# A change to a kernel

A Trainium2 kernel in raw Bass. Each change is traced through the code before it is run; then its result is given, and at the end why.

## The inputs

From the reference program:

~~~python
kernel_name = 'mk_macaron_d1_jaxref_r8_b28879'
_drawn_inputs = setup_inputs
def setup_inputs(seed: int=0):
    np.random.seed(seed)
    _w = jnp.asarray
    def _L0_attn_setup():
        import jax, jax.numpy as jnp
        import numpy as np
        D_MODEL = 256
        D_HEAD = 128
        N_HEADS = 16
        D_LATENT = 64
        B = 2
        S = 256
        key = jax.random.key(seed)
        ks = jax.random.split(key, 6)
        sc = 0.02
        return {'x': jax.random.normal(ks[0], (B, S, D_MODEL), jnp.float32), 'W_down': jax.random.normal(ks[1], (D_LATENT, D_MODEL), jnp.float32) * sc, 'W_uk': jax.random.normal(ks[2], (N_HEADS * D_HEAD, D_LATENT), jnp.float32) * sc, 'W_uv': jax.random.normal(ks[3], (N_HEADS * D_HEAD, D_LATENT), jnp.float32) * sc, 'W_q': jax.random.normal(ks[4], (N_HEADS * D_HEAD, D_MODEL), jnp.float32) * sc, 'W_o': jax.random.normal(ks[5], (D_MODEL, N_HEADS * D_HEAD), jnp.float32) * sc}
    _L0_attn_in = _L0_attn_setup()
    def _L0_ffn_setup():
        import jax, jax.numpy as jnp
        import numpy as np
        import math
        NUM_EXPERTS = 12
        TOP_K = 2
        CAP_FACTOR = 1.25
        key = jax.random.key(seed)
        k0, k1, k2, k3, k4 = jax.random.split(key, 5)
        B, S, H, F = (4, 512, 256, 32)
        hidden_states = jax.random.normal(k0, (B, S, H), jnp.float32)
        gate_w = jax.random.normal(k1, (NUM_EXPERTS, H), jnp.float32) * 0.02
        w1 = jax.random.normal(k2, (NUM_EXPERTS, F, H), jnp.float32) * 0.02
        w2 = jax.random.normal(k3, (NUM_EXPERTS, H, F), jnp.float32) * 0.02
        w3 = jax.random.normal(k4, (NUM_EXPERTS, F, H), jnp.float32) * 0.02
        return dict(hidden_states=hidden_states, gate_w=gate_w, w1=w1, w2=w2, w3=w3)
    _L0_ffn_in = _L0_ffn_setup()
    _d = {'L0_attn_x': _L0_attn_in['x'], 'L0_attn_W_down': _L0_attn_in['W_down'], 'L0_attn_W_uk': _L0_attn_in['W_uk'], 'L0_attn_W_uv': _L0_attn_in['W_uv'], 'L0_attn_W_q': _L0_attn_in['W_q'], 'L0_attn_W_o': _L0_attn_in['W_o'], 'L0_ffn_gate_w': _L0_ffn_in['gate_w'], 'L0_ffn_w1': _L0_ffn_in['w1'], 'L0_ffn_w2': _L0_ffn_in['w2'], 'L0_ffn_w3': _L0_ffn_in['w3']}
    _x0 = _d['L0_attn_x']
    _d['L0_attn_x'] = jax.random.normal(jax.random.fold_in(jax.random.key(seed), 1), (2, 512, 256), dtype=_x0.dtype)
    del _x0
    return _d
def setup_inputs(seed=0):
    import zlib
    import numpy as np
    out = dict(_drawn_inputs(seed))
    spreads = {}
    factors = {'L0_attn_W_down': 7.206,
     'L0_attn_W_uk': 8.0,
     'L0_attn_W_uv': 6.324,
     'L0_attn_W_q': 8.0,
     'L0_attn_W_o': 6.436,
     'L0_ffn_gate_w': 8.0,
     'L0_ffn_w1': 8.0,
     'L0_ffn_w2': 8.0,
     'L0_ffn_w3': 8.0}
    for name, (base, spread) in spreads.items():
        noise = np.random.default_rng([zlib.crc32(name.encode()), seed]).standard_normal(out[name].shape)
        drawn = base * np.exp(spread * noise) if base else spread * noise
        out[name] = jnp.asarray(drawn.astype(out[name].dtype))
    for name, factor in factors.items():
        out[name] = (out[name] * factor).astype(out[name].dtype)
    return out
~~~

## The kernel

This version passes the check below. Parts that the changes do not touch are left out, as marked.

~~~python
import concourse.bass as bass
from concourse import mybir
from contextlib import ExitStack
def bass_macaron_moe_mla_moe(
    nc: bass.Bass,
    x_in: bass.AP,
    W_down: bass.AP,
    W_uk: bass.AP,
    W_uv: bass.AP,
    W_q: bass.AP,
    W_o: bass.AP,
    gate_w: bass.AP,
    w1: bass.AP,
    w2: bass.AP,
    w3: bass.AP,
    out: bass.AP,
):
    F32 = mybir.dt.float32
    BF16 = mybir.dt.bfloat16
    FP16 = mybir.dt.float16
    I32 = mybir.dt.int32
    ALU = mybir.AluOpType
    ACT = mybir.ActivationFunctionType
    AX = mybir.AxisListType
    P = 128
    B, SEQ, D = x_in.shape
    T = B * SEQ
    NB = T // P
    SB = SEQ // P
    DC = D // P
    HALF = T // 2
    HB = HALF // P
    E, F, _ = w1.shape
    EF = E * F
    FC = EF // P
    EPC = P // F
    CAP = -(-T * 5 // (E * 4))
    LAT = W_down.shape[0]
    H = W_uk.shape[0] // P
    NP = H // 2
    SCALE = 1.0 / float(P) ** 0.5
    EPS = 1e-5
    HUGE = 1.5e38
    HEAD_UNITS = [[(0, 2, 0), (0, 0, 3 * P)], [(0, 3, 0)], [(0, 1, 0), (1, 1, 2 * P)],
                  [(1, 2, 0), (1, 0, 3 * P)], [(1, 3, 0)]]
    HU = len(HEAD_UNITS)
    UNITS = 2 * HU
    LAST_UNIT = [2, 4]
    SCORE_BANK = [0, 1, 7, 2, 0, 1, 2, 0, 1, 7]
    HELD_BY = [-3, -2, -1, -4, 0, 1, 3, 4, 5, None]
    CTX_T_BANK = [(0, 7), (1, 2)]
    OUT_BANK = [3, 4]
    x_d = x_in.rearrange("b s d -> (b s) d").rearrange("(n p) d -> p n d", p=P)
    out_d = out.rearrange("b s d -> (b s) d").rearrange("(n p) d -> p n d", p=P)
    ctx = ExitStack()
    with ctx:
        def sb(name, shape, dt):
            return ctx.enter_context(nc.sbuf_tensor(name, shape, dt))
        def sem(name):
            return ctx.enter_context(nc.semaphore(name))
        ident = sb("ident", [P, P], F32)
        identb = sb("identb", [P, P], BF16)
# ... lines 63 to 68 left out
        X = sb("X", [P, NB, D], F32)
# ... lines 70 to 75 left out
        ve = sb("ve", [P, NB], F32)
        std = sb("std", [P, NB], F32)
        rstd = sb("rstd", [P, NB], F32)
        ffn_buf = sb("ffn_buf", [P, 4, T], F32)
        g = ffn_buf[:, 0:FC, :]
        h1c = ffn_buf[:, FC, :].rearrange("p (b n) -> p b n", b=2)
        hT_hi = sb("hT_hi", [P, FC, T], BF16)
        hT_lo = sb("hT_lo", [P, FC, T], BF16)
        lg = sb("lg", [P, NB, E], F32)
        eq = sb("eq", [P, NB, E], F32)
        tb = sb("tb", [P, NB, E], F32)
        cp = sb("cp", [P, NB, E], F32)
        l2 = sb("l2", [P, NB, E], F32)
        top = sb("top", [P, 2, NB], F32)
# ... lines 90 to 94 left out
        rw = sb("rw", [P, 2, NB], F32)
        chosen = sb("chosen", [P, 2, NB, E], BF16)
        kept = sb("kept", [P, 2, NB, E], F32)
        wgt = sb("wgt", [P, NB, E], F32)
        wgt_hl = sb("wgt_hl", [P, NB, 2, E], BF16)
        wgtT = sb("wgtT", [2 * E, T], BF16)
        w1n = sb("w1n", [P, FC, D], F32)
        w3n = sb("w3n", [P, FC, D], F32)
        w2n = sb("w2n", [P, DC, EF], F32)
        gaten = sb("gaten", [E, D], F32)
        wdn = sb("wdn", [LAT, D], F32)
        gateT = sb("gateT", [P, DC, E], F32)
        gate_rest = sb("gate_rest", [P, DC, E], F32)
        gate_parts = sb("gate_parts", [P, DC, 3, E], BF16)
        w1T = [sb("w1T_hi", [P, DC, EF], BF16), sb("w1T_lo", [P, DC, EF], BF16)]
        w3T = [sb("w3T_hi", [P, DC, EF], BF16), sb("w3T_lo", [P, DC, EF], BF16)]
        w2T = [sb("w2T_hi", [P, FC, D], BF16), sb("w2T_lo", [P, FC, D], BF16)]
        wdT = [sb("wdT_hi", [P, DC, 2, LAT], BF16), sb("wdT_lo", [P, DC, 2, LAT], BF16)]
        wuk = sb("wuk", [P, H, LAT], F32)
        wuv = sb("wuv", [P, H, LAT], F32)
        wqo = sb("wqo", [P, 2, H * D], F32)
        wq = wqo[:, 0, :].rearrange("p (h d) -> p h d", h=H)
        wo = wqo[:, 1, :].rearrange("p (c n) -> p c n", c=DC)
        uc = wqo[:, :, :].rearrange("p a n -> p (a n)").bitcast(BF16).rearrange("p (h t) -> p h t", h=H)
        woT_buf = sb("woT_buf", [P, 2, H * D], BF16)
        woT = [woT_buf[:, part, :].rearrange("p (h d) -> p h d", h=H) for part in range(2)]
        c_hi = woT_buf[:, :, :].rearrange("p a n -> p (a n)").rearrange("p (n c) -> p n c", n=NB)
        wuv_hl = [sb("wuv_hi", [P, H, LAT], BF16), sb("wuv_lo", [P, H, LAT], BF16)]
        c_lo = ffn_buf[:, :, :].rearrange("p a n -> p (a n)").bitcast(BF16).rearrange("p (n c) -> p n c", n=NB)
        Mq = [sb("Mq_hi", [P, DC, H, LAT], BF16), sb("Mq_lo", [P, DC, H, LAT], BF16)]
        Nv = [sb("Nv_hi", [P, NP, D], BF16), sb("Nv_lo", [P, NP, D], BF16)]
        latT_hi = sb("latT_hi", [P, T], BF16)
        latT_lo = sb("latT_lo", [P, T], BF16)
        lat = sb("lat", [P, NB, 2 * LAT + 1], BF16)
        stage = sb("stage", [P, 2, 2, T], BF16)
        prob = sb("prob", [P, 2, SEQ], F32)
        pT_hi = sb("pT_hi", [P, 2, SEQ], FP16)
        pT_lo = sb("pT_lo", [P, 2, SEQ], FP16)
        nmax = sb("nmax", [P, UNITS, 2], F32)
        rsum = sb("rsum", [P, B, SB], F32)
        craw = sb("craw", [P, B, SB, LAT], F32)
        cst = sb("cst", [P, B, SB, LAT], F32)
        bank = [ctx.enter_context(nc.psum_tensor(f"bank{i}", [P, 512], F32)) for i in range(8)]
# ... lines 138 to 166 left out
        x_added = [sem(f"x_added{i}") for i in range(3)]
# ... lines 168 to 186 left out
        u_hi = sem("u_hi")
        u_lo = sem("u_lo")
        u_moved = [sem(f"u_moved{t}") for t in range(2)]
# ... lines 190 to 196 left out
        rsum_ready = sem("rsum_ready")
        ctx_free = sem("ctx_free")
        cst_ready = sem("cst_ready")
        chi_ready = sem("chi_ready")
        clo_ready = sem("clo_ready")
        chi_last = sem("chi_last")
        clo_last = sem("clo_last")
        cT_ps = sem("cT_ps")
        cThi_ready = sem("cThi_ready")
        cTlo_ready = sem("cTlo_ready")
        attn_ps = sem("attn_ps")
        stored = sem("stored")
        dve_step = sem("dve_step")
        block = ctx.enter_context(nc.Block())
        def weight_splits():
            for n, wT in enumerate((w1T, w3T)):
# ... lines 213 to 218 left out
        N_W = 2 * DC + 3
        GATE_AT = D + DC * LAT
        def tokens(t):
            return slice(t * HALF, (t + 1) * HALF)
        def blk(n):
            return slice(n * P, (n + 1) * P)
        def beyond(i, j):
            return isinstance(i, int) and i * UNITS + j >= NP * UNITS
        @block.sync
        def _(sp):
            sp.dma_start(X[:, 0:HB // 2, :], x_d[:, 0:HB // 2, :]).then_inc(ld["x0"], 16)
            sp.dma_start(w3n[:, :, :], w3.rearrange("e f d -> (e f) d").rearrange("(j p) d -> p j d", p=P)).then_inc(ld["w3"], 16)
            sp.dma_start(gaten[:, :], gate_w).then_inc(ld["gate"], 16)
            for c in range(DC):
                sp.dma_start(w2n[:, c, :].rearrange("p (e f) -> p e f", e=E),
                             w2[:, blk(c), :].rearrange("e p f -> p e f")).then_inc(ld["w2"], 16)
            sp.dma_start(wdn[:, :], W_down).then_inc(ld["wd"], 16)
            sp.dma_start(wq, W_q.rearrange("(h p) d -> p h d", p=P)).then_inc(ld["wq"], 16)
            sp.dma_start(wuk[:, :, :], W_uk.rearrange("(h p) l -> p h l", p=P)).then_inc(ld["wuk"], 16)
            sp.dma_start(wo, W_o.rearrange("(c p) n -> p c n", p=P)).then_inc(ld["wo"], 16)
            sp.dma_start(wuv[:, :, :], W_uv.rearrange("(h p) l -> p h l", p=P)).then_inc(ld["wuv"], 16)
            sp.wait_ge(woT_hi, 8)
            with sp.Fori(0, NP) as i:
                for t in range(2):
                    sp.wait_ge(u_lo, i * 2 + (t + 1))
                    for side in range(2):
                        for part in range(2):
                            sp.dma_start(uc[LAT * part:LAT * (part + 1), bass.ds(i * 2 + side, 1), tokens(t)],
                                         stage[LAT * side:LAT * (side + 1), 0, part:part + 1, tokens(t)]).then_inc(u_moved[t], 16)
            for n in range(NB):
                sp.wait_ge(x_added[2], n + 1)
                sp.dma_start(out_d[:, n, :], X[:, n, :]).then_inc(stored, 16)
            sp.wait_ge(stored, 16 * NB)
        @block.gpsimd
        def _(pool):
            nc.gpsimd.memset(onesb[:, :], 1.0).then_inc(ones_ready, 1)
            nc.gpsimd.memset(ident[:, :], 0.0)
            nc.gpsimd.memset(tri[:, :], 1.0)
            nc.gpsimd.memset(maskneg[:, :], 0.0)
            nc.gpsimd.memset(sel[:, :, :], 0.0)
            nc.gpsimd.memset(lat[:, :, LAT:LAT + 1], 1.0)
            nc.gpsimd.iota(rank_i[:, :, :], pattern=[[0, NB], [-1, E]], base=E, channel_multiplier=0).then_inc(const_step, 1)
            pool.wait_ge(const_step, 1)
            nc.gpsimd.affine_select(out=ident[:, :], in_=ident[:, :], compare_op=ALU.not_equal, fill=1.0,
                                    base=0, pattern=[[-1, P]], channel_multiplier=1)
            nc.gpsimd.affine_select(out=tri[:, :], in_=tri[:, :], compare_op=ALU.is_ge, fill=0.0,
                                    base=0, pattern=[[1, P]], channel_multiplier=-1)
            nc.gpsimd.affine_select(out=maskneg[:, :], in_=maskneg[:, :], compare_op=ALU.is_ge, fill=-1e30,
                                    base=0, pattern=[[-1, P]], channel_multiplier=1)
            nc.gpsimd.tensor_copy(rank[:, :, :], rank_i[:, :, :])
            nc.gpsimd.affine_select(out=sel[:, :, :], in_=sel[:, :, :], compare_op=ALU.not_equal, fill=1.0,
                                    base=0, pattern=[[EPC, FC], [1, EPC], [0, F]], channel_multiplier=-1).then_inc(const_step, 1)
            pool.wait_ge(const_step, 2)
            nc.gpsimd.tensor_copy(identb[:, :], ident[:, :])
            nc.gpsimd.affine_select(out=sel[:, :, :], in_=sel[:, :, :], compare_op=ALU.not_equal, fill=1.0,
                                    base=E, pattern=[[EPC, FC], [1, EPC], [0, F]], channel_multiplier=-1).then_inc(consts, 1)
            def ffn(L):
                for c in range(DC):
                    pool.wait_ge(xT_32[L], c + 1)
                    nc.gpsimd.tensor_tensor(xT_lo[:, c, tokens(0)], xT[:, c, :], xT_hi[:, c, tokens(0)],
                                            ALU.subtract).then_inc(xTlo_ready[2 * L], 1)
                if L == 0:
                    pool.wait_ge(w_lo, N_W + 1)
                    nc.gpsimd.tensor_copy(gate_parts[:, :, 0, :], gateT[:, :, :]).then_inc(gate_step, 1)
                    pool.wait_ge(gate_step, 1)
                    nc.gpsimd.tensor_tensor(gate_rest[:, :, :], gateT[:, :, :], gate_parts[:, :, 0, :], ALU.subtract).then_inc(gate_step, 1)
                    pool.wait_ge(gate_step, 2)
                    nc.gpsimd.tensor_copy(gate_parts[:, :, 1, :], gate_rest[:, :, :]).then_inc(gate_step, 1)
                    pool.wait_ge(gate_step, 3)
                    nc.gpsimd.tensor_tensor(gate_parts[:, :, 2, :], gate_rest[:, :, :], gate_parts[:, :, 1, :], ALU.subtract).then_inc(gate_step, 1)
                for s in (0, 1, 3):
                    t, j = divmod(s, FC)
                    pool.wait_ge(hThi_ready[L], s + 1)
                    nc.gpsimd.tensor_tensor(hT_lo[:, j, tokens(t)], g[:, j, tokens(t)], hT_hi[:, j, tokens(t)],
                                            ALU.subtract).then_inc(hTlo_pool[L], 1)
            ffn(0)
            pool.wait_ge(ld["wuv"], 16)
            nc.gpsimd.tensor_copy(wuv_hl[0][:, :, :], wuv[:, :, :]).then_inc(wuv_hi, 1)
            pool.wait_ge(wuv_hi, 1)
            nc.gpsimd.tensor_tensor(wuv_hl[1][:, :, :], wuv[:, :, :], wuv_hl[0][:, :, :], ALU.subtract).then_inc(wuv_lo, 1)
            pool.wait_ge(n_hi, 4)
            with pool.Fori(0, H - 1) as h:
                for b in range(B):
                    pool.wait_ge(rsum_ready, h * B + (b + 1))
                    pool.wait_ge(ctx_free, h * B + (B + b + 1))
                    nc.gpsimd.tensor_tensor(cst[:, b, :, :], craw[:, b, :, :],
                                            rsum[:, b, :].unsqueeze(2).to_broadcast([P, SB, LAT]), ALU.mult).then_inc(cst_ready, 1)
                    pool.wait_ge(cst_ready, h * B + (b + 1))
                    nc.gpsimd.tensor_copy(c_hi[:, SB * b:SB * (b + 1), bass.ts(h, LAT)], cst[:, b, :, :]).then_inc(chi_ready, 1)
                    pool.wait_ge(chi_ready, h * B + (b + 1))
                    nc.gpsimd.tensor_tensor(c_lo[:, SB * b:SB * (b + 1), bass.ts(h, LAT)], cst[:, b, :, :],
                                            c_hi[:, SB * b:SB * (b + 1), bass.ts(h, LAT)], ALU.subtract).then_inc(clo_ready, 1)
            ffn(1)
        @block.scalar
        def _(act):
            act.dma_start(X[:, HB // 2:HB, :], x_d[:, HB // 2:HB, :]).then_inc(ld["x0"], 16)
            act.dma_start(w1n[:, :, :], w1.rearrange("e f d -> (e f) d").rearrange("(j p) d -> p j d", p=P)).then_inc(ld["w1"], 16)
            act.dma_start(X[:, HB:NB, :], x_d[:, HB:NB, :]).then_inc(ld["x1"], 16)
            def layernorm_std(i, t):
                act.wait_ge(var_ready[i], t + 1)
                half = slice(t * HB, (t + 1) * HB)
                nc.scalar.activation(std[:, half], ve[:, half], ACT.Sqrt).then_inc(std_ready[i], 1)
            def split_xT(L, t):
                for c in range(DC):
                    act.wait_ge(xT_ps[2 * L], DC * t + c + 1)
                    nc.scalar.copy(xT_hi[:, c, tokens(t)], bank[6 - 2 * t + c][:, :]).then_inc(xThi_ready[2 * L], 1)
                if t == 0:
                    for c in range(DC):
                        nc.scalar.copy(xT[:, c, :], bank[6 + c][:, :]).then_inc(xT_32[L], 1)
            def ffn(L):
                def copy_h1(s):
                    act.wait_ge(h_ps[L], s + 1)
                    if s >= 2:
                        act.wait_ge(z_ready[L], s - 1)
                    nc.scalar.copy(h1c[:, s % 2, :], bank[2 * (s % 2)][:, :]).then_inc(h1_ready[L], 1)
                def silu(s):
                    t, j = divmod(s, FC)
                    act.wait_ge(z_ready[L], s + 1)
                    nc.scalar.activation(g[:, j, tokens(t)], g[:, j, tokens(t)], ACT.Silu).then_inc(silu_ready[L], 1)
                def split_h(s):
                    t, j = divmod(s, FC)
                    act.wait_ge(hw_ready[L], s + 1)
                    nc.scalar.copy(hT_hi[:, j, tokens(t)], g[:, j, tokens(t)]).then_inc(hThi_ready[L], 1)
                copy_h1(0)
                split_xT(L, 1)
                copy_h1(1)
                silu(0)
                silu(1)
                act.wait_ge(dlt_ready[L], 1)
                nc.scalar.activation(e2[:, :], dlt[:, :], ACT.Exp).then_inc(e2_ready[L], 1)
                copy_h1(2)
                copy_h1(3)
                silu(2)
                silu(3)
                split_h(0)
                split_h(1)
                copy_h1(4)
                silu(4)
                split_h(2)
                copy_h1(5)
                silu(5)
                for s in range(3, 2 * FC):
                    split_h(s)
# ... lines 362 to 370 left out
            for k in range(4):
                act.wait_ge(m_ps, k + 1)
                c, hg = divmod(k, 2)
                nc.scalar.activation(Mq[0][:, c, 8 * hg:8 * hg + 8, :].rearrange("p h l -> p (h l)"), bank[4 + k][:, :],
# ... lines 375 to 377 left out
            for k in range(2 * DC):
                t, c = divmod(k, DC)
                act.wait_ge(xT_ps[1], k + 1)
                nc.scalar.copy(xT_hi[:, c, tokens(t)], bank[k][:, :]).then_inc(xThi_ready[1], 1)
            def split_woT(k):
                act.wait_ge(woT_ps, k + 1)
                nc.scalar.copy(woT[0][:, 2 * k:2 * k + 2, :].rearrange("p h d -> p (h d)"), bank[4 + k % 3][:, :]).then_inc(woT_hi, 1)
            def split_N(k):
                act.wait_ge(n_ps, k + 1)
                nc.scalar.copy(Nv[0][:, 2 * k:2 * k + 2, :].rearrange("p h d -> p (h d)"), bank[3 + k][:, :]).then_inc(n_hi, 1)
            def split_queries(i, t):
                if not isinstance(i, int):
                    act.wait_ge(u_moved[t], i * 64)
                act.wait_ge(u_ps, i * 2 + (t + 1))
                nc.scalar.copy(stage[:, 0, 0, tokens(t)], bank[7][:, :]).then_inc(u_hi, 1)
            def exponent(i, j):
                u = j % UNITS
                act.wait_ge(max_ready, i * UNITS + (j + 1))
                for n, (b, q, at) in enumerate(HEAD_UNITS[u % HU]):
                    cols = slice(at, at + P * (q + 1))
                    last = nc.scalar.activation(prob[:, u % 2, cols], bank[SCORE_BANK[u]][:, cols], ACT.Exp,
                                                bias=nmax[:, u, n:n + 1])
                last.then_inc(prob_ready, 1)
            def split(i, j):
                act.wait_ge(pT_ps, i * UNITS + (j + 1))
                nc.scalar.copy(pT_hi[:, j % 2, :], bank[3 + j % 2][:, :]).then_inc(pThi_ready, 1)
            def attention_step(i, j, queries=True):
                if not beyond(i, j + 3):
                    exponent(i, j + 3)
                if queries and j in (1, 3):
                    split_queries(i + 1, j // 2)
                if not beyond(i, j + 2):
                    split(i, j + 2)
# ... lines 411 to 415 left out
            for t in range(2):
                act.wait_ge(lat_ps, t + 1)
                nc.scalar.copy(latT_hi[:, tokens(t)], bank[t][:, :]).then_inc(lat_hi, 1)
            split_queries(0, 1)
            act.wait_ge(lat_ps, 3)
            nc.scalar.copy(lat[:, :, 0:LAT], bank[2][:, :].rearrange("p (n l) -> p n l", n=NB)).then_inc(lat_hi, 1)
            for k in range(4):
                split_N(k)
# ... lines 424 to 430 left out
                for j in range(1, UNITS + 1):
                    attention_step(i, j)
            for j in range(1, UNITS - 2):
                attention_step(NP - 1, j, queries=False)
            def split_last_context(b):
                act.wait_ge(ctx_free, (H - 1) * B + B + b + 1)
                nc.scalar.copy(c_hi[:, SB * b:SB * (b + 1), (H - 1) * LAT:H * LAT], cst[:, b, :, :]).then_inc(chi_last, 1)
            def context_hi(r, waited):
                act.wait_ge(cT_ps, waited)
                nc.scalar.copy(stage[:, r, 0, :], bank[CTX_T_BANK[r][0]][:, :].bitcast(BF16)).then_inc(cThi_ready, 1)
            split_last_context(0)
            context_hi(0, 1)
            split_last_context(1)
            with act.Fori(0, HB // 2) as i:
                context_hi(1, i * 2 + 2)
                context_hi(0, i * 2 + 3)
            layernorm_std(2, 0)
            for n in range(HB + 1, NB):
                context_hi(n % 2, n + 1)
            split_xT(1, 0)
            layernorm_std(2, 1)
            ffn(1)
        @block.vector
        def _(dve):
            steps = [0]
            def link(ins):
                steps[0] += 1
                ins.then_inc(dve_step, 1)
                dve.wait_ge(dve_step, steps[0])
            def variances(i, t):
# ... lines 461 to 465 left out
                aggregate(i, t)
            def statistics(k, n, waited):
                dve.wait_ge(x_added[k], waited)
                nc.vector.bn_stats(st[:, bass.ds(n, 1), :].rearrange("p a s -> p (a s)"),
                                   X[:, bass.ds(n, 1), :].rearrange("p a d -> p (a d)")).then_inc(st_ready, 1)
            def aggregate(i, t):
                half = range(HB * t, HB * (t + 1))
                dve.wait_ge(st_ready, NB * i + HB * (t + 1))
                for n in half:
                    last = nc.vector.bn_aggr(mv[:, n, :], st[:, n, :])
                link(last)
                nc.vector.tensor_scalar_add(ve[:, HB * t:HB * (t + 1)], mv[:, HB * t:HB * (t + 1), 1], EPS).then_inc(var_ready[i], 1)
            def normalise_tokens(i, t):
                dve.wait_ge(std_ready[i], t + 1)
                link(nc.vector.reciprocal(rstd[:, HB * t:HB * (t + 1)], std[:, HB * t:HB * (t + 1)]))
                for n in range(HB * t, HB * (t + 1)):
                    nc.vector.tensor_scalar(xn[:, n, :], X[:, n, :], mv[:, n, 0:1], rstd[:, n:n + 1],
                                            ALU.subtract, ALU.mult).then_inc(xn_ready[i], 1)
            def split_xT(L):
                for c in range(DC):
                    dve.wait_ge(xThi_ready[2 * L], DC + c + 1)
                    nc.vector.tensor_tensor(xT_lo[:, c, tokens(1)], bank[4 + c][:, :], xT_hi[:, c, tokens(1)],
                                            ALU.subtract).then_inc(xTlo_ready[2 * L], 1)
            def split_weights(ks):
                for k, (src, dst) in enumerate(weight_splits()):
                    if k in ks:
                        dve.wait_ge(w_hi, N_W if k >= N_W - 2 else k + 1)
                        nc.vector.tensor_tensor(dst[1], src, dst[0], ALU.subtract).then_inc(w_lo, 1)
            def over_experts(v):
                return v.unsqueeze(2).to_broadcast([P, NB, E])
# ... lines 496 to 502 left out
                def product(s):
                    t, j = divmod(s, FC)
                    dve.wait_ge(h1_ready[L], s + 1)
                    nc.vector.tensor_tensor(g[:, j, tokens(t)], h1c[:, s % 2, :], bank[2 * (s % 2) + 1][:, :],
                                            ALU.mult).then_inc(z_ready[L], 1)
# ... lines 508 to 513 left out
                def split_h(s):
                    t, j = divmod(s, FC)
                    dve.wait_ge(hThi_ready[L], s + 1)
                    nc.vector.tensor_tensor(hT_lo[:, j, tokens(t)], g[:, j, tokens(t)], hT_hi[:, j, tokens(t)],
                                            ALU.subtract).then_inc(hTlo_dve[L], 1)
# ... lines 519 to 585 left out
            for k in range(4):
# ... lines 587 to 589 left out
                nc.vector.scalar_tensor_tensor(out=lo, in0=bank[4 + k][:, :], scalar=SCALE, in1=hi,
                                               op0=ALU.mult, op1=ALU.subtract).then_inc(m_lo, 1)
            for k in range(2 * DC):
                t, c = divmod(k, DC)
                dve.wait_ge(xThi_ready[1], k + 1)
                nc.vector.tensor_tensor(xT_lo[:, c, tokens(t)], bank[k][:, :], xT_hi[:, c, tokens(t)],
                                        ALU.subtract).then_inc(xTlo_ready[1], 1)
            def split_woT(k):
                dve.wait_ge(woT_hi, k + 1)
                hi, lo = (w[:, 2 * k:2 * k + 2, :].rearrange("p h d -> p (h d)") for w in woT)
                nc.vector.tensor_tensor(lo, bank[4 + k % 3][:, :], hi, ALU.subtract).then_inc(woT_lo, 1)
            def split_N(k):
                dve.wait_ge(n_hi, k + 1)
                hi, lo = (m[:, 2 * k:2 * k + 2, :].rearrange("p h d -> p (h d)") for m in Nv)
                nc.vector.tensor_tensor(lo, bank[3 + k][:, :], hi, ALU.subtract).then_inc(n_lo, 1)
            def split_queries(i, t):
                dve.wait_ge(u_hi, i * 2 + (t + 1))
                nc.vector.tensor_tensor(stage[:, 0, 1, tokens(t)], bank[7][:, :], stage[:, 0, 0, tokens(t)],
                                        ALU.subtract).then_inc(u_lo, 1)
            def row_max(i, j):
                u = j % UNITS
                dve.wait_ge(s_ps, i * UNITS + (j + 1))
                parts = HEAD_UNITS[u % HU]
                src = bank[SCORE_BANK[u]]
                if len({q for _, q, _ in parts}) == 1:
                    last = nc.vector.tensor_reduce(nmax[:, u, 0:len(parts)], src[:, :].rearrange("p (a n) -> p a n", a=len(parts)),
                                                   AX.X, ALU.max, negate=True)
                else:
                    for n, (b, q, at) in enumerate(parts):
                        last = nc.vector.tensor_reduce(nmax[:, u, n:n + 1], src[:, at:at + P * (q + 1)], AX.X, ALU.max, negate=True)
                last.then_inc(max_ready, 1)
            def split(i, j):
                dve.wait_ge(pThi_ready, i * UNITS + (j + 1))
                nc.vector.tensor_tensor(pT_lo[:, j % 2, :], bank[3 + j % 2][:, :], pT_hi[:, j % 2, :],
                                        ALU.subtract).then_inc(pTlo_ready, 1)
            def take_context(i, side, b):
                src = bank[5 + b][:, 0:SB * (LAT + 1)].rearrange("p (q l) -> p q l", q=SB)
                dve.wait_ge(clo_ready, i * (2 * B) + (side * B + 1 + b))
                dve.wait_ge(ctx_ps, i * (2 * B) + (side * B + b + 1))
                nc.vector.reciprocal(rsum[:, b, :], src[:, :, LAT]).then_inc(rsum_ready, 1)
                nc.vector.tensor_copy(craw[:, b, :, :], src[:, :, 0:LAT]).then_inc(ctx_free, 1)
            def normalise_last(b):
                src = bank[5 + b][:, 0:SB * (LAT + 1)].rearrange("p (q l) -> p q l", q=SB)
                dve.wait_ge(clo_ready, (H - 1) * B + 1 + b)
                dve.wait_ge(ctx_ps, (H - 1) * B + b + 1)
                nc.vector.reciprocal(rsum[:, b, :], src[:, :, LAT]).then_inc(rsum_ready, 1)
                dve.wait_ge(rsum_ready, (H - 1) * B + b + 1)
                nc.vector.tensor_tensor(cst[:, b, :, :], src[:, :, 0:LAT],
                                        rsum[:, b, :].unsqueeze(2).to_broadcast([P, SB, LAT]), ALU.mult).then_inc(ctx_free, 1)
            def attention_step(i, j, queries=True):
                side, unit = divmod(j - 1, HU)
                if j and unit in LAST_UNIT:
                    take_context(i, side, LAST_UNIT.index(unit))
                if not beyond(i, j + 1):
                    split(i, j + 1)
                if not beyond(i, j + 4):
                    row_max(i, j + 4)
                if queries and j in (1, 3):
                    split_queries(i + 1, j // 2)
# ... lines 649 to 653 left out
            for t in range(2):
                dve.wait_ge(lat_hi, t + 1)
                nc.vector.tensor_tensor(latT_lo[:, tokens(t)], bank[t][:, :], latT_hi[:, tokens(t)],
                                        ALU.subtract).then_inc(lat_lo, 1)
            split_queries(0, 1)
            dve.wait_ge(lat_hi, 3)
            nc.vector.tensor_tensor(lat[:, :, LAT + 1:2 * LAT + 1], bank[2][:, :].rearrange("p (n l) -> p n l", n=NB),
                                    lat[:, :, 0:LAT], ALU.subtract).then_inc(lat_lo, 1)
            nc.vector.memset(rsum[:, :, :], 0.0).then_inc(ctx_free, B)
            nc.vector.memset(cst[:, :, :, :], 0.0).then_inc(clo_ready, B)
            for k in range(4):
                split_N(k)
# ... lines 666 to 670 left out
                for j in range(1, UNITS + 1):
                    attention_step(i, j)
            for j in range(1, UNITS - 2):
                attention_step(NP - 1, j, queries=False)
            def split_last_context(b):
                dve.wait_ge(chi_last, b + 1)
                nc.vector.tensor_tensor(c_lo[:, SB * b:SB * (b + 1), (H - 1) * LAT:H * LAT], cst[:, b, :, :],
                                        c_hi[:, SB * b:SB * (b + 1), (H - 1) * LAT:H * LAT], ALU.subtract).then_inc(clo_last, b + 1)
            def context_lo(r, waited):
                dve.wait_ge(cThi_ready, waited)
                nc.vector.tensor_copy(stage[:, r, 1, :], bank[CTX_T_BANK[r][1]][:, :].bitcast(BF16)).then_inc(cTlo_ready, 1)
            def add_attention(r, n, waited):
                dve.wait_ge(attn_ps, waited)
                nc.vector.tensor_tensor(X[:, bass.ds(n, 1), :], X[:, bass.ds(n, 1), :],
                                        bank[OUT_BANK[r]][:, 0:D].unsqueeze(1), ALU.add).then_inc(x_added[1], 1)
            normalise_last(0)
            split(NP - 1, UNITS - 1)
            split_last_context(0)
            context_lo(0, 1)
            normalise_last(1)
            split_last_context(1)
            def two_blocks(i):
                context_lo(1, i * 2 + 2)
                add_attention(0, i * 2, i * 2 + 1)
                context_lo(0, i * 2 + 3)
                statistics(1, i * 2, i * 2 + 1)
                add_attention(1, i * 2 + 1, i * 2 + 2)
                statistics(1, i * 2 + 1, i * 2 + 2)
            with dve.Fori(0, HB // 2) as i:
                two_blocks(i)
            aggregate(2, 0)
            for i in range(HB // 2, NB // 2 - 1):
                two_blocks(i)
            normalise_tokens(2, 0)
            context_lo(1, NB)
            add_attention(0, NB - 2, NB - 1)
            statistics(1, NB - 2, NB - 1)
            add_attention(1, NB - 1, NB)
            statistics(1, NB - 1, NB)
            aggregate(2, 1)
            normalise_tokens(2, 1)
            split_xT(1)
            ffn(1)
        @block.tensor
        def _(pe):
            mm = nc.tensor.matmul
            def split_product(dst, left, right, K, start=True, stop=True):
                terms = [(0, 0, k) for k in range(K)] + [(0, 1, k) for k in range(K)] + [(1, 0, k) for k in range(K)]
                for n, (a, b, k) in enumerate(terms):
                    last = mm(dst, left(k)[a], right(k)[b], start=start and n == 0, stop=stop and n == len(terms) - 1)
                return last
            def transpose_xn(i, t, banks):
                pe.wait_ge(xn_ready[i], HB * (t + 1))
                for c in range(DC):
                    for n in range(HB):
                        last = nc.tensor.transpose(bank[banks + c][:, blk(n)], xn[:, HB * t + n, blk(c)], ident[:, :])
                    last.then_inc(xT_ps[i], 1)
            def ffn(L):
                HIDDEN = [(0, n, w, k) for n in range(2) for w in range(2) for k in range(DC)]
                HI = len(HIDDEN)
# ... lines 731 to 772 left out
                def positions():
                    pe.wait_ge(dlt_ready[L], 1)
                    picks = chosen[:, :, :, :].rearrange("p s n e -> p (s n e)")
                    G = 2 * NB
# ... lines 777 to 923 left out
            def attention_step(i, j, with_queries=True):
                if with_queries and j in (1, 3):
                    queries(i + 1, j // 2)
                if not beyond(i, j + 4):
                    scores(i, j + 4)
                context(i, j)
                if not beyond(i, j + 2):
                    transposes(i, j + 2)
# ... lines 932 to 963 left out
            scores(0, 3)
            transposes(0, 1)
            attention_step(0, 0)
            with pe.Fori(0, NP - 1) as i:
                for j in range(1, UNITS + 1):
                    attention_step(i, j)
            for j in range(1, UNITS - 1):
                attention_step(NP - 1, j, with_queries=False)
            def transpose_context(r, n):
                for part, src in enumerate((c_hi, c_lo)):
                    for k in range(NP):
                        last = nc.tensor.transpose(bank[CTX_T_BANK[r][part]][:, :].bitcast(BF16)[:, blk(k)], src[:, n, blk(k)], identb[:, :])
                last.then_inc(cT_ps, 1)
            def project(r, waited):
                pe.wait_ge(cTlo_ready, waited)
                split_product(bank[OUT_BANK[r]][:, 0:D],
                              lambda k: [stage[:, r, part, blk(k)] for part in range(2)],
                              lambda k: [m[:, k, :] for m in Nv], NP).then_inc(attn_ps, 1)
            pe.wait_ge(clo_ready, B * (H - 1) + 1)
            pe.wait_ge(clo_last, 1)
            transpose_context(0, 0)
            attention_step(NP - 1, UNITS - 1, with_queries=False)
            pe.wait_ge(clo_ready, B * H)
            def two_blocks(i):
                transpose_context(1, i * 2 + 1)
                project(0, i * 2 + 1)
                transpose_context(0, i * 2 + 2)
                project(1, i * 2 + 2)
            with pe.Fori(0, HB // 2) as i:
                pe.wait_ge(clo_last, i + 1)
                two_blocks(i)
            for i in range(HB // 2, NB // 2 - 1):
                two_blocks(i)
            transpose_context(1, NB - 1)
            project(0, NB - 1)
            transpose_xn(2, 0, 6)
            project(1, NB)
            pe.wait_ge(x_added[1], NB - 1)
            ffn(1)
_INS = ['L0_attn_x', 'L0_attn_W_down', 'L0_attn_W_uk', 'L0_attn_W_uv', 'L0_attn_W_q', 'L0_attn_W_o',
        'L0_ffn_gate_w', 'L0_ffn_w1', 'L0_ffn_w2', 'L0_ffn_w3']
_OUTS = [((2, 512, 256), 'float32')]
def kernel(**inputs):
# ... lines 1007 to 1012 left out
    for name in _INS:
        a = _np.ascontiguousarray(inputs[name])
        arrays[f"in_{name}_dram"] = a
        args.append(nc.dram_tensor(f"in_{name}_dram", a.shape, _mybir.dt.from_np(a.dtype), kind="ExternalInput").ap())
    for i, (shape, dtype) in enumerate(_OUTS):
        dt = _mybir.dt.from_np(_np.dtype(dtype))
        args.append(nc.dram_tensor(f"out_{i}_dram", shape, dt, kind="ExternalOutput").ap())
# ... lines 1020 to 1024 left out
~~~

## The check

Each version is built for the chip and then run in the instruction-level simulator with its race detector on. The run must end, and the outputs must be finite and agree with the reference within bounds. A version can fail by a data race, a semaphore race, a deadlock, NaN or inf, wrong values, a read of memory that it has not written, or a refusal by the build. The simulator fills memory that was never written with NaN and refuses most reads of bytes that still belong to an earlier tile.

## Change 1, to the kernel above

~~~diff
--- before.py
+++ after.py
@@ -48,8 +48,7 @@
     LAST_UNIT = [2, 4]
     SCORE_BANK = [0, 1, 7, 2, 0, 1, 2, 0, 1, 7]
     HELD_BY = [-3, -2, -1, -4, 0, 1, 3, 4, 5, None]
-    CTX_T_BANK = [(0, 7), (1, 2)]
-    OUT_BANK = [3, 4]
+    OUT_BANK = [2, 0, 1, 7, 3, 2, 5, 4]
     x_d = x_in.rearrange("b s d -> (b s) d").rearrange("(n p) d -> p n d", p=P)
     out_d = out.rearrange("b s d -> (b s) d").rearrange("(n p) d -> p n d", p=P)
     ctx = ExitStack()
@@ -79,8 +78,17 @@
         ffn_buf = sb("ffn_buf", [P, 4, T], F32)
         g = ffn_buf[:, 0:FC, :]
         h1c = ffn_buf[:, FC, :].rearrange("p (b n) -> p b n", b=2)
-        hT_hi = sb("hT_hi", [P, FC, T], BF16)
-        hT_lo = sb("hT_lo", [P, FC, T], BF16)
+        cT = sb("cT", [P, NP, 2, NB, P], BF16)
+        cT_flat = cT[:, :, :, :, :].rearrange("p i a n t -> p (i a n t)")
+        taken = [0]
+        def within_cT(size, dt):
+            at = taken[0]
+            taken[0] += size * (2 if dt == F32 else 1)
+            assert taken[0] <= NP * 2 * NB * P
+            piece = cT_flat[:, at:taken[0]]
+            return piece.bitcast(F32) if dt == F32 else piece
+        hT_hi = within_cT(FC * T, BF16).rearrange("p (j t) -> p j t", j=FC)
+        hT_lo = within_cT(FC * T, BF16).rearrange("p (j t) -> p j t", j=FC)
         lg = sb("lg", [P, NB, E], F32)
         eq = sb("eq", [P, NB, E], F32)
         tb = sb("tb", [P, NB, E], F32)
@@ -98,9 +106,9 @@
         wgt = sb("wgt", [P, NB, E], F32)
         wgt_hl = sb("wgt_hl", [P, NB, 2, E], BF16)
         wgtT = sb("wgtT", [2 * E, T], BF16)
-        w1n = sb("w1n", [P, FC, D], F32)
-        w3n = sb("w3n", [P, FC, D], F32)
-        w2n = sb("w2n", [P, DC, EF], F32)
+        w1n = within_cT(FC * D, F32).rearrange("p (j d) -> p j d", j=FC)
+        w3n = within_cT(FC * D, F32).rearrange("p (j d) -> p j d", j=FC)
+        w2n = within_cT(DC * EF, F32).rearrange("p (c f) -> p c f", c=DC)
         gaten = sb("gaten", [E, D], F32)
         wdn = sb("wdn", [LAT, D], F32)
         gateT = sb("gateT", [P, DC, E], F32)
@@ -110,23 +118,23 @@
         w3T = [sb("w3T_hi", [P, DC, EF], BF16), sb("w3T_lo", [P, DC, EF], BF16)]
         w2T = [sb("w2T_hi", [P, FC, D], BF16), sb("w2T_lo", [P, FC, D], BF16)]
         wdT = [sb("wdT_hi", [P, DC, 2, LAT], BF16), sb("wdT_lo", [P, DC, 2, LAT], BF16)]
-        wuk = sb("wuk", [P, H, LAT], F32)
-        wuv = sb("wuv", [P, H, LAT], F32)
+        wuk = within_cT(H * LAT, F32).rearrange("p (h l) -> p h l", h=H)
+        wuv = within_cT(H * LAT, F32).rearrange("p (h l) -> p h l", h=H)
         wqo = sb("wqo", [P, 2, H * D], F32)
         wq = wqo[:, 0, :].rearrange("p (h d) -> p h d", h=H)
         wo = wqo[:, 1, :].rearrange("p (c n) -> p c n", c=DC)
         uc = wqo[:, :, :].rearrange("p a n -> p (a n)").bitcast(BF16).rearrange("p (h t) -> p h t", h=H)
         woT_buf = sb("woT_buf", [P, 2, H * D], BF16)
         woT = [woT_buf[:, part, :].rearrange("p (h d) -> p h d", h=H) for part in range(2)]
-        c_hi = woT_buf[:, :, :].rearrange("p a n -> p (a n)").rearrange("p (n c) -> p n c", n=NB)
+        c_hi = woT_buf[:, :, :].rearrange("p a n -> p (a n)").rearrange("p (i n c) -> p i n c", i=NP, n=NB)
         wuv_hl = [sb("wuv_hi", [P, H, LAT], BF16), sb("wuv_lo", [P, H, LAT], BF16)]
-        c_lo = ffn_buf[:, :, :].rearrange("p a n -> p (a n)").bitcast(BF16).rearrange("p (n c) -> p n c", n=NB)
+        c_lo = ffn_buf[:, :, :].rearrange("p a n -> p (a n)").bitcast(BF16).rearrange("p (i n c) -> p i n c", i=NP, n=NB)
         Mq = [sb("Mq_hi", [P, DC, H, LAT], BF16), sb("Mq_lo", [P, DC, H, LAT], BF16)]
         Nv = [sb("Nv_hi", [P, NP, D], BF16), sb("Nv_lo", [P, NP, D], BF16)]
         latT_hi = sb("latT_hi", [P, T], BF16)
         latT_lo = sb("latT_lo", [P, T], BF16)
         lat = sb("lat", [P, NB, 2 * LAT + 1], BF16)
-        stage = sb("stage", [P, 2, 2, T], BF16)
+        stage = sb("stage", [P, 2, T], BF16)
         prob = sb("prob", [P, 2, SEQ], F32)
         pT_hi = sb("pT_hi", [P, 2, SEQ], FP16)
         pT_lo = sb("pT_lo", [P, 2, SEQ], FP16)
@@ -201,9 +209,9 @@
         clo_ready = sem("clo_ready")
         chi_last = sem("chi_last")
         clo_last = sem("clo_last")
-        cT_ps = sem("cT_ps")
-        cThi_ready = sem("cThi_ready")
-        cTlo_ready = sem("cTlo_ready")
+        cT_early = sem("cT_early")
+        cT_mid = sem("cT_mid")
+        cT_last = [sem(f"cT_last{b}") for b in range(B)]
         attn_ps = sem("attn_ps")
         stored = sem("stored")
         dve_step = sem("dve_step")
@@ -238,13 +246,26 @@
             sp.dma_start(wo, W_o.rearrange("(c p) n -> p c n", p=P)).then_inc(ld["wo"], 16)
             sp.dma_start(wuv[:, :, :], W_uv.rearrange("(h p) l -> p h l", p=P)).then_inc(ld["wuv"], 16)
             sp.wait_ge(woT_hi, 8)
-            with sp.Fori(0, NP) as i:
+            def transpose_context(i, first, until, done):
+                for part, c in enumerate((c_hi, c_lo)):
+                    sp.dma_start_transpose(cT[:, i, part, first:until, :],
+                                           c[:, i, first:until, :].rearrange("p n c -> p (n c)")).then_inc(done, 16)
+            for i in range(NP):
                 for t in range(2):
                     sp.wait_ge(u_lo, i * 2 + (t + 1))
                     for side in range(2):
                         for part in range(2):
-                            sp.dma_start(uc[LAT * part:LAT * (part + 1), bass.ds(i * 2 + side, 1), tokens(t)],
-                                         stage[LAT * side:LAT * (side + 1), 0, part:part + 1, tokens(t)]).then_inc(u_moved[t], 16)
+                            sp.dma_start(uc[LAT * part:LAT * (part + 1), i * 2 + side:i * 2 + side + 1, tokens(t)],
+                                         stage[LAT * side:LAT * (side + 1), part:part + 1, tokens(t)]).then_inc(u_moved[t], 16)
+                if i >= 2:
+                    sp.wait_ge(clo_ready, B + 2 * B * (i - 1))
+                    transpose_context(i - 2, 0, NB, cT_early)
+            sp.wait_ge(clo_ready, B + 2 * B * (NP - 1))
+            transpose_context(NP - 2, 0, NB, cT_mid)
+            for b in range(B):
+                sp.wait_ge(clo_ready, B + 2 * B * (NP - 1) + b + 1)
+                sp.wait_ge(clo_last, b + 1)
+                transpose_context(NP - 1, SB * b, SB * (b + 1), cT_last[b])
             for n in range(NB):
                 sp.wait_ge(x_added[2], n + 1)
                 sp.dma_start(out_d[:, n, :], X[:, n, :]).then_inc(stored, 16)
@@ -297,17 +318,22 @@
             pool.wait_ge(wuv_hi, 1)
             nc.gpsimd.tensor_tensor(wuv_hl[1][:, :, :], wuv[:, :, :], wuv_hl[0][:, :, :], ALU.subtract).then_inc(wuv_lo, 1)
             pool.wait_ge(n_hi, 4)
-            with pool.Fori(0, H - 1) as h:
+            def divide_context(i, side):
                 for b in range(B):
-                    pool.wait_ge(rsum_ready, h * B + (b + 1))
-                    pool.wait_ge(ctx_free, h * B + (B + b + 1))
+                    of_head = slice(LAT * side, LAT * (side + 1))
+                    pool.wait_ge(rsum_ready, i * (2 * B) + (side * B + b + 1))
+                    pool.wait_ge(ctx_free, i * (2 * B) + (side * B + B + b + 1))
                     nc.gpsimd.tensor_tensor(cst[:, b, :, :], craw[:, b, :, :],
                                             rsum[:, b, :].unsqueeze(2).to_broadcast([P, SB, LAT]), ALU.mult).then_inc(cst_ready, 1)
-                    pool.wait_ge(cst_ready, h * B + (b + 1))
-                    nc.gpsimd.tensor_copy(c_hi[:, SB * b:SB * (b + 1), bass.ts(h, LAT)], cst[:, b, :, :]).then_inc(chi_ready, 1)
-                    pool.wait_ge(chi_ready, h * B + (b + 1))
-                    nc.gpsimd.tensor_tensor(c_lo[:, SB * b:SB * (b + 1), bass.ts(h, LAT)], cst[:, b, :, :],
-                                            c_hi[:, SB * b:SB * (b + 1), bass.ts(h, LAT)], ALU.subtract).then_inc(clo_ready, 1)
+                    pool.wait_ge(cst_ready, i * (2 * B) + (side * B + b + 1))
+                    hi, lo = (c[:, bass.ds(i, 1), SB * b:SB * (b + 1), of_head].rearrange("p i n l -> p (i n) l") for c in (c_hi, c_lo))
+                    nc.gpsimd.tensor_copy(hi, cst[:, b, :, :]).then_inc(chi_ready, 1)
+                    pool.wait_ge(chi_ready, i * (2 * B) + (side * B + b + 1))
+                    nc.gpsimd.tensor_tensor(lo, cst[:, b, :, :], hi, ALU.subtract).then_inc(clo_ready, 1)
+            with pool.Fori(0, NP - 1) as i:
+                for side in range(2):
+                    divide_context(i, side)
+            divide_context(NP - 1, 0)
             ffn(1)
         @block.scalar
         def _(act):
@@ -389,7 +415,7 @@
                 if not isinstance(i, int):
                     act.wait_ge(u_moved[t], i * 64)
                 act.wait_ge(u_ps, i * 2 + (t + 1))
-                nc.scalar.copy(stage[:, 0, 0, tokens(t)], bank[7][:, :]).then_inc(u_hi, 1)
+                nc.scalar.copy(stage[:, 0, tokens(t)], bank[7][:, :]).then_inc(u_hi, 1)
             def exponent(i, j):
                 u = j % UNITS
                 act.wait_ge(max_ready, i * UNITS + (j + 1))
@@ -434,19 +460,10 @@
                 attention_step(NP - 1, j, queries=False)
             def split_last_context(b):
                 act.wait_ge(ctx_free, (H - 1) * B + B + b + 1)
-                nc.scalar.copy(c_hi[:, SB * b:SB * (b + 1), (H - 1) * LAT:H * LAT], cst[:, b, :, :]).then_inc(chi_last, 1)
-            def context_hi(r, waited):
-                act.wait_ge(cT_ps, waited)
-                nc.scalar.copy(stage[:, r, 0, :], bank[CTX_T_BANK[r][0]][:, :].bitcast(BF16)).then_inc(cThi_ready, 1)
+                nc.scalar.copy(c_hi[:, NP - 1, SB * b:SB * (b + 1), LAT:2 * LAT], cst[:, b, :, :]).then_inc(chi_last, 1)
             split_last_context(0)
-            context_hi(0, 1)
             split_last_context(1)
-            with act.Fori(0, HB // 2) as i:
-                context_hi(1, i * 2 + 2)
-                context_hi(0, i * 2 + 3)
             layernorm_std(2, 0)
-            for n in range(HB + 1, NB):
-                context_hi(n % 2, n + 1)
             split_xT(1, 0)
             layernorm_std(2, 1)
             ffn(1)
@@ -604,7 +621,7 @@
                 nc.vector.tensor_tensor(lo, bank[3 + k][:, :], hi, ALU.subtract).then_inc(n_lo, 1)
             def split_queries(i, t):
                 dve.wait_ge(u_hi, i * 2 + (t + 1))
-                nc.vector.tensor_tensor(stage[:, 0, 1, tokens(t)], bank[7][:, :], stage[:, 0, 0, tokens(t)],
+                nc.vector.tensor_tensor(stage[:, 1, tokens(t)], bank[7][:, :], stage[:, 0, tokens(t)],
                                         ALU.subtract).then_inc(u_lo, 1)
             def row_max(i, j):
                 u = j % UNITS
@@ -674,39 +691,23 @@
                 attention_step(NP - 1, j, queries=False)
             def split_last_context(b):
                 dve.wait_ge(chi_last, b + 1)
-                nc.vector.tensor_tensor(c_lo[:, SB * b:SB * (b + 1), (H - 1) * LAT:H * LAT], cst[:, b, :, :],
-                                        c_hi[:, SB * b:SB * (b + 1), (H - 1) * LAT:H * LAT], ALU.subtract).then_inc(clo_last, b + 1)
-            def context_lo(r, waited):
-                dve.wait_ge(cThi_ready, waited)
-                nc.vector.tensor_copy(stage[:, r, 1, :], bank[CTX_T_BANK[r][1]][:, :].bitcast(BF16)).then_inc(cTlo_ready, 1)
-            def add_attention(r, n, waited):
-                dve.wait_ge(attn_ps, waited)
-                nc.vector.tensor_tensor(X[:, bass.ds(n, 1), :], X[:, bass.ds(n, 1), :],
-                                        bank[OUT_BANK[r]][:, 0:D].unsqueeze(1), ALU.add).then_inc(x_added[1], 1)
+                hi, lo = (c[:, NP - 1, SB * b:SB * (b + 1), LAT:2 * LAT] for c in (c_hi, c_lo))
+                nc.vector.tensor_tensor(lo, cst[:, b, :, :], hi, ALU.subtract).then_inc(clo_last, 1)
+            def add_attention(n):
+                dve.wait_ge(attn_ps, n + 1)
+                nc.vector.tensor_tensor(X[:, n, :], X[:, n, :], bank[OUT_BANK[n]][:, 0:D], ALU.add).then_inc(x_added[1], 1)
             normalise_last(0)
             split(NP - 1, UNITS - 1)
             split_last_context(0)
-            context_lo(0, 1)
             normalise_last(1)
             split_last_context(1)
-            def two_blocks(i):
-                context_lo(1, i * 2 + 2)
-                add_attention(0, i * 2, i * 2 + 1)
-                context_lo(0, i * 2 + 3)
-                statistics(1, i * 2, i * 2 + 1)
-                add_attention(1, i * 2 + 1, i * 2 + 2)
-                statistics(1, i * 2 + 1, i * 2 + 2)
-            with dve.Fori(0, HB // 2) as i:
-                two_blocks(i)
-            aggregate(2, 0)
-            for i in range(HB // 2, NB // 2 - 1):
-                two_blocks(i)
-            normalise_tokens(2, 0)
-            context_lo(1, NB)
-            add_attention(0, NB - 2, NB - 1)
-            statistics(1, NB - 2, NB - 1)
-            add_attention(1, NB - 1, NB)
-            statistics(1, NB - 1, NB)
+            for n in range(NB):
+                add_attention(n)
+                statistics(1, n, n + 1)
+                if n == HB - 1:
+                    aggregate(2, 0)
+                if n == HB:
+                    normalise_tokens(2, 0)
             aggregate(2, 1)
             normalise_tokens(2, 1)
             split_xT(1)
@@ -967,37 +968,30 @@
             with pe.Fori(0, NP - 1) as i:
                 for j in range(1, UNITS + 1):
                     attention_step(i, j)
-            for j in range(1, UNITS - 1):
+            TERMS = [(0, 0), (0, 1), (1, 0)]
+            def project(n, first, until):
+                for i in range(first, until):
+                    for part, w in TERMS:
+                        last = mm(bank[OUT_BANK[n]][:, 0:D], cT[:, i, part, n, :], Nv[w][:, i, :],
+                                  start=(i == 0 and (part, w) == TERMS[0]), stop=(i == NP - 1 and (part, w) == TERMS[-1]))
+                if until == NP:
+                    last.then_inc(attn_ps, 1)
+            for j in range(1, UNITS):
                 attention_step(NP - 1, j, with_queries=False)
-            def transpose_context(r, n):
-                for part, src in enumerate((c_hi, c_lo)):
-                    for k in range(NP):
-                        last = nc.tensor.transpose(bank[CTX_T_BANK[r][part]][:, :].bitcast(BF16)[:, blk(k)], src[:, n, blk(k)], identb[:, :])
-                last.then_inc(cT_ps, 1)
-            def project(r, waited):
-                pe.wait_ge(cTlo_ready, waited)
-                split_product(bank[OUT_BANK[r]][:, 0:D],
-                              lambda k: [stage[:, r, part, blk(k)] for part in range(2)],
-                              lambda k: [m[:, k, :] for m in Nv], NP).then_inc(attn_ps, 1)
-            pe.wait_ge(clo_ready, B * (H - 1) + 1)
-            pe.wait_ge(clo_last, 1)
-            transpose_context(0, 0)
-            attention_step(NP - 1, UNITS - 1, with_queries=False)
-            pe.wait_ge(clo_ready, B * H)
-            def two_blocks(i):
-                transpose_context(1, i * 2 + 1)
-                project(0, i * 2 + 1)
-                transpose_context(0, i * 2 + 2)
-                project(1, i * 2 + 2)
-            with pe.Fori(0, HB // 2) as i:
-                pe.wait_ge(clo_last, i + 1)
-                two_blocks(i)
-            for i in range(HB // 2, NB // 2 - 1):
-                two_blocks(i)
-            transpose_context(1, NB - 1)
-            project(0, NB - 1)
-            transpose_xn(2, 0, 6)
-            project(1, NB)
+            pe.wait_ge(cT_early, 16 * 2 * (NP - 2))
+            for n in range(HB):
+                project(n, 0, NP - 2)
+            pe.wait_ge(cT_mid, 16 * 2)
+            pe.wait_ge(cT_last[0], 16 * 2)
+            for n in range(HB):
+                project(n, NP - 2, NP)
+            pe.wait_ge(cT_last[1], 16 * 2)
+            for n in range(HB, NB):
+                if n == NB - 1:
+                    transpose_xn(2, 0, 6)
+                if n == HB + 1:
+                    pe.wait_ge(x_added[1], 1)
+                project(n, 0, NP)
             pe.wait_ge(x_added[1], NB - 1)
             ffn(1)
 _INS = ['L0_attn_x', 'L0_attn_W_down', 'L0_attn_W_uk', 'L0_attn_W_uv', 'L0_attn_W_q', 'L0_attn_W_o',
~~~

### Trace

1. Hunks in order.
   - `CTX_T_BANK` goes; `OUT_BANK` becomes eight banks.
   - `cT` is added, and `hT_hi/lo`, `w1n`, `w3n`, `w2n`, `wuk`, `wuv` become pieces of it.
   - `c_hi`, `c_lo` are re-laid as `[P, i, n, c]`; `stage` loses one dimension.
   - `cT_ps`, `cThi_ready`, `cTlo_ready` give way to `cT_early`, `cT_mid`, `cT_last[2]`.
   - SP: the loop is unrolled and DMA transposes of the context are added.
   - Pool: the loop runs by pair and side.
   - ACT and DVE: the PSUM copies of the transposed context go; the `add_attention` loop is flat; `clo_last` rises by 1 each time.
   - PE: its context transposes go; `project` is rewritten and reads `cT`.

2. Sizes. T=1024, NB=8, NP=8, H=16, FC=3, DC=2, EF=384, D=256. `cT` holds 8·2·8·128 = 16384 bf16 per partition. Pieces: hT_hi 0–3071, hT_lo 3072–6143, w1n to 7679, w3n to 9215, w2n to 10751, wuk to 12799, wuv to 14847. The assert holds, and every fp32 piece starts at an even element. Space: +32 KiB for `cT`, −12 for hT, −9 for the three weights, −8 for wuk and wuv, −4 for `stage`; a net shrink. `c_hi` and `c_lo` each need 8·8·128 = 8192 bf16, the sizes of `woT_buf` and of `ffn_buf` viewed as bf16.

3. Does a DMA into `cT` overwrite something still needed? The first, pair 0, covers elements 0–2047, inside `hT_hi`. It is issued after `sp.wait_ge(clo_ready, B + 2 * B * (i - 1))` at i=2, value 6. DVE's memset gives 2 and Pool gives 4, so pair 0 is divided. That follows PE's context matmuls, which follow ffn(0) in PE order. `wuv` (pairs 6 and 7) is read by Pool's `wuv_hl` instructions, before its first `clo_ready` increment. The fp32 weights are consumed before attention; their transposes are partly left out, but ffn(0) and the pre-attention products need their results. Those bytes are dead by then.

4. In the other direction, ffn(1) writes `hT_hi` only behind `hw_ready[L]`, downstream of PE's hidden products. PE issues those after all `project` calls, and the TensorE page has matmuls completing in program order. `c_lo` bytes reused as `g` and `h1c` are written after PE has passed `cT_early`, `cT_mid` and both `cT_last` waits, hence after every transpose has read its source.

5. SP thresholds. i=2 waits for 6 and transposes pair 0. i=5 waits for 2+4·4=18 and transposes pair 3. i=7 waits for 26 and transposes pair 5. After the loop 30 releases pair 6. For b=0: `clo_ready` 31 covers Pool's side 0 and `clo_last` 1 covers side 1, with ACT's `c_hi` write ordered through `chi_last`. For b=1: 32 and 2. Pool's total is 15·2 = 30, plus 2 gives 32, so all are reachable.

6. Can SP's new wait starve the query moves? At iteration i SP first moves queries of pair i, produced at steps j=1,3 of pair i−1. It then waits for pair i−2, whose last `take_context` is at j=10 of pair i−2, earlier in DVE order. Pool needs only `rsum_ready` and `ctx_free` for it. No cycle forms. `u_moved[t]` still gets 4·16=64 per pair, matching `i * 64`.

7. DMA semaphores. `cT_early` receives six pairs · 2 · 16 = 192, and PE waits for `16 * 2 * (NP - 2)` = 192. `cT_mid` and each `cT_last` get 32 and are waited for at 32. The DMA page warns that partial values of a shared semaphore say nothing; each wait here is for the complete total.

8. Transpose legality. The source is `[128, 1024]` (or `[128, 512]`) bf16 and the destination `cT[:, i, part, first:until, :]` is `[128, 8 or 4, 128]` in SBUF, issued from SP. The DMA page asks for HWDGE, SBUF destination, 2-byte dtype and partitions in multiples of 16; all are met. Destination slices begin at multiples of 512 bf16, so 32-byte alignment within the tensor holds. Two streams transposing together would corrupt, but SP is the only printed issuer. Natural block mapping gives `cT[c, i, part, n, t]` = `c[t, i, n, c]`. The exact builder semantics of the 3-D destination are not printed.

9. Products. lhsT is `cT[:, i, part, n, :]`, [128 features, 128 tokens], and rhs is `Nv[w][:, i, :]`, [128, 256]. Side·64+l selects the same feature order as the former flat head·64+l. The three terms match the old ones. For n=0..3, accumulation opens at i=0, pauses after i=5 and resumes in the same bank; the intervening starts are in other banks, so the PSUM page's per-bank clear does no harm.

10. Banks for the first four: 2, 0, 1, 7. Unit 9 scored in bank 7; PE's `transposes(7, 9)` at j=7 consumes its probabilities, so ACT's and DVE's reads of all score banks come earlier. Its wait is among the left-out lines, though the data need is plain. n=4 uses bank 3, whose reader `split(NP-1, 8)` is before the last `clo_last`. n=5 reuses bank 2: `pe.wait_ge(x_added[1], 1)` orders it after `add_attention(0)`. n=6 uses bank 5, read by `normalise_last(0)`; n=7 uses bank 4, read by `split(NP - 1, UNITS - 1)`; both precede `cT_last[1]`.

11. `transpose_xn(2, 0, 6)` writes banks 6 and 7. Bank 6 was read by `normalise_last(1)`. Bank 7 holds n=3, still unread? The wait is `xn_ready[2]` ≥ 4, raised by `normalise_tokens(2, 0)` after `add_attention(4)` in DVE order. DVE needs `attn_ps` 5, already issued by PE before n=7, and ACT's `layernorm_std(2, 0)` needs nothing from PE's later work. No race, no cycle.

12. ffn(1) begins after `x_added[1]` ≥ 7, so the output banks 2,0,1,7,3,2,5 are drained; only bank 4 may be pending, as in the old layout where n=7 sat in bank 4. The second xn transpose into 4 and 5 needs all eight adds. `st_ready` reaches 16+4=20 at n=3 for `aggregate(2, 0)` and 24 for `aggregate(2, 1)`.

13. Pool operands. `c[:, bass.ds(i, 1), ...].rearrange("p i n l -> p (i n) l")` merges a size-1 dimension with stride 1024 into n of stride 128. A size-1 dimension has no effective stride, giving `[128, 4, 64]` equal to `cst[:, b, :, :]`; whether the builder insists on matching strides is not shown. The waits `i*4 + side*2 + b + 1` reproduce the old h=2i+side counts. Waits for the removed semaphores are removed with their increments in all printed code.

14. Weighing: no race, cycle or wrong index was found. The riskiest new access is the DMA transpose into `cT` over former weight and hT bytes; `sp.wait_ge(clo_ready, B + 2 * B * (i - 1))` and the PE waits on `cT_early`, `cT_mid` and `cT_last` close it. Residual risk lies in how the builder takes the transpose's shapes and the size-1 merge. The forecast is a pass.

Verdict before the run: it passes the check (chance of passing: 79 in 100).

### Result

The version passed the check. It also gave the right result on a Trainium2 chip.

## Why change 1 passed

A near version failed with a data race:

~~~text
PsumBankConflict: PSUM bank conflict (core 0): PE WRITE(bank2) and the earlier DVE READ(bank2) both use PSUM bank 2, partitions 0-31, and nothing orders them: the earlier instruction is DVE instruction #438 and engine PE is only synchronized with DVE instructions through #436.
Prior Instruction I-1155 : DVE TensorTensor wait:S[attn_ps]>=8 out=[dt.float32@X_set+1792:[[2048, 128], [1, 256]]] in=[dt.float32@X_set+1792:[[2048, 128], [1, 256]], dt.float32@bank2_set:[[512, 128], [1, 256]]] op=AluOpType.add  update:S[x_added1]++1
[cut]
~~~

From that version to this one:

~~~diff
--- before.py
+++ after.py
@@ -49,5 +49,5 @@
     SCORE_BANK = [0, 1, 7, 2, 0, 1, 2, 0, 1, 7]
     HELD_BY = [-3, -2, -1, -4, 0, 1, 3, 4, 5, None]
-    OUT_BANK = [2, 0, 1, 7, 3, 4, 5, 2]
+    OUT_BANK = [2, 0, 1, 7, 3, 2, 5, 4]
     x_d = x_in.rearrange("b s d -> (b s) d").rearrange("(n p) d -> p n d", p=P)
     out_d = out.rearrange("b s d -> (b s) d").rearrange("(n p) d -> p n d", p=P)
@@ -990,4 +990,6 @@
                 if n == NB - 1:
                     transpose_xn(2, 0, 6)
+                if n == HB + 1:
+                    pe.wait_ge(x_added[1], 1)
                 project(n, 0, NP)
             pe.wait_ge(x_added[1], NB - 1)
~~~

The easiest break is PSUM bank reuse now that eight blocks pass through seven banks. `project(0, ...)` and `project(5, ...)` share bank 2; `pe.wait_ge(x_added[1], 1)`, placed at `n == HB + 1` = 5, makes PE wait until DVE's `add_attention(0)` has read it.

The last block is the other end. Before `ffn(1)` PE waits only for `x_added[1]` at `NB - 1` = 7, so the eighth add may still be reading. Here it reads bank 4, which PE next overwrites with the second xn transpose, after all eight adds. In the near version `OUT_BANK` ended in 2. The message names DVE #438, the add behind `attn_ps>=8`, reading bank 2 while PE is synchronized only through #436, the seventh add. The PE write is likely one of `ffn(1)`'s first hidden products: `copy_h1` reads `bank[2 * (s % 2)]`, so banks 0 to 3 are theirs. The PE instruction is cut from the message. Swapping banks 2 and 4 moves the unguarded read out of those banks and makes the early wait necessary.

The rule is the message's: accesses by two engines to one bank and quadrant must be ordered. The Trainium skill's PSUM page calls an actual overlap `PSUM_COLLISION`. The near version on a chip: not run. In the original, the last block sat in bank 4 too.

The trace in hindsight. The forecast was right. Steps 10 to 12 decided it: bank 2 reused behind `pe.wait_ge(x_added[1], 1)`, bank 7 behind `xn_ready[2]`, and only bank 4 possibly unread when `ffn(1)` begins. Recounted: 14848 of 16384 elements taken, `cT_early` 6·2·16 = 192, `clo_ready` 30 + 2 = 32, `st_ready` 20 and 24. Step 12 leaned on the left-out hidden products for which banks PE writes first; the printed `copy_h1` and `product` support it. Steps 3 and 10 also used left-out readers and waits. The result settles the doubts of step 8 on the transpose's 3-D destination and of step 13 on merging a size-1 dimension; the chip run agrees.

To carry over. When output blocks are reassigned to PSUM banks, list for each bank its last reader and next writer, and compare the wait's count with that reader. A wait one short of the total is safe only if the last block's bank is not written in that block's quadrants before a further wait or a barrier covers that block's read.
